# A change to a kernel

A Trainium2 kernel in raw Bass. Each change is traced through the code before it is run; then its result is given, and at the end why.

## The inputs

From the reference program:

~~~python
kernel_name = 'mk_cond_seq_d2_seqx_r2_0f648b'
~~~

The reference program's inputs, by name, type and shape:

~~~text
x: float32 [8, 512, 512]
fside_BxS_0: float32 [8, 512]
cond_1024: float32 [8, 512]
L0_cond_Wq: float32 [512, 512]
L0_cond_bq: float32 [512]
L0_cond_Wk: float32 [512, 512]
L0_cond_bk: float32 [512]
L0_cond_Wv: float32 [512, 512]
L0_cond_bv: float32 [512]
L0_cond_W1: float32 [512, 2048]
L0_cond_b1: float32 [2048]
L0_cond_W2: float32 [2048, 512]
L0_cond_b2: float32 [512]
L0_cond_Wc: float32 [1024, 3072]
L0_cond_bc: float32 [3072]
L0_cond_ln1_g: float32 [512]
L0_cond_ln1_b: float32 [512]
L0_cond_ln2_g: float32 [512]
L0_cond_ln2_b: float32 [512]
L1_cond_norm1_g: float32 [512]
L1_cond_norm1_b: float32 [512]
L1_cond_Wq: float32 [512, 512]
L1_cond_Wk: float32 [512, 512]
L1_cond_Wv: float32 [512, 512]
L1_cond_Wo: float32 [512, 512]
L1_cond_norm2_g: float32 [512]
L1_cond_norm2_b: float32 [512]
L1_cond_W1: float32 [512, 2048]
L1_cond_W2: float32 [2048, 512]
L1_cond_ada_W: float32 [512, 3072]
L1_cond_ada_b: float32 [3072]
~~~

## The kernel

This version passes the check below. Parts that the changes do not touch are left out, as marked.

~~~python
from contextlib import ExitStack
import concourse.bass as bass
import numpy as np
from concourse import mybir
F32 = mybir.dt.float32
F32R = mybir.dt.float32r
ACT = mybir.ActivationFunctionType
ALU = mybir.AluOpType
AX = mybir.AxisListType
B, S, D = 8, 512, 512
P = 128
KC = D // P
TT = S // P
FF = 4 * D
FC = FF // P
H = 16
HD = D // H
HG = P // HD
EPS = 1e-5
SCALE0 = float(D) ** -0.5
SCALE1 = float(HD) ** -0.5
PA, PB, PC, PD = range(4)
TURN_TRANSPOSES = [KC, KC, KC + 3 * H, KC]
W_UNITS = [6, FC, 8, FC]
W_FIRST = [0, 6, 6 + FC, 14 + FC]
def seq(phase, n):
    return n + B * phase
def transposes_before(phase, n):
    return KC + sum([KC * B, KC * B, (KC + 3 * H) * B][:phase]) + TURN_TRANSPOSES[phase] * n
QKV_BANK = [4, 5, 6, 7] + 2 * [4, 5, 2, 3]
N_CONST = 21
LN_STEPS = 14
MOD_STEPS = 16
T_ORDER = [(0, 0), (0, 1), (0, 2), (1, 0), (1, 1)]
for _h in range(H):
    T_ORDER += [x for x in ((_h + 2, 0), (_h + 2, 1), (_h + 1, 2)) if x[0] < H]
T_USE = {x: i for i, x in enumerate(T_ORDER)}
def build(nc, a):
    ctx = ExitStack()
    with ctx:
        def sb(name, shape, dt=F32):
            return ctx.enter_context(nc.sbuf_tensor(name, shape, dt))
        def sem(name):
            return ctx.enter_context(nc.semaphore(name))
        R = sb("pe_operands", [P, 40960], F32R)
        W_SLOT = 2048
        def r(at, *shape):
            ap = R[:, at:at + int(np.prod(shape))]
            return ap if len(shape) == 1 else ap.rearrange("p (a b) -> p a b", b=shape[-1])
        XH, XL = r(32768, KC, S), r(34816, KC, S)
        A_W = [[r(W_SLOT * (2 * w + part), KC, D) for part in range(2)] for w in range(3)]
        A_QH, A_QL, A_KH, A_KL, A_VH, A_VL, A_PH, A_PL = [r(12288 + 2048 * i, 4, 512) for i in range(8)]
        SLOT_OF = {PB: [(j + 14) % FC for j in range(FC)], PD: list(range(FC))}
# ... lines 54 to 56 left out
        HH = [r(36864 + 1024 * i, 512) for i in range(4)]
        HL = [r(36864 + 1024 * i + 512, 512) for i in range(4)]
        C_W = [[r(W_SLOT * (2 * w + part), KC, D) for part in range(2)] for w in range(4)]
        VS = r(16384, TT, H * 96)
        VSH = VS.rearrange("p t (h c) -> p t h c", c=96)
        QS = [r(22528 + 384 * i, TT, 96) for i in range(2)]
        KS = [r(23296 + 384 * i, TT, 96) for i in range(2)]
        QT = [r(24064 + 1024 * i, S) for i in range(3)]
        KT = [r(24576 + 1024 * i, S) for i in range(3)]
        PTH = [r(at, TT, S) for at in (27136, 36864)]
        PTL = [r(at, TT, S) for at in (29184, 38912)]
        OTH = [XH[:, k] for k in range(KC - 1)] + [r(31232, S)]
        OTL = [XL[:, k] for k in range(KC - 1)] + [r(31744, S)]
        MM = sb("minus_max_r", [P, 3, TT], F32R)
        ID_R = sb("identity_r", [P, P], F32R)
        F = sb("work", [P, 12288])
        def f(at, *shape):
            ap = F[:, at:at + int(np.prod(shape))]
            return ap if len(shape) == 1 else ap.rearrange("p (a b) -> p a b", b=shape[-1])
        XLN, Y, XRES = f(0, TT, D), f(2048, KC, S), f(4096, TT, D)
        TMP = [f(6144, 512), f(6656, 512)]
        GATE = f(7168, 512)
        A_P = f(7680, TT, S)
        A_VT = [f(9728, 512), f(10240, 512)]
        BV = f(10752, 512)
        HID = [f(7680 + 512 * i, 512) for i in range(4)]
        B2 = f(9728, 512)
        KF, QF = XLN, Y
        PE = [f(7680 + 512 * i, 512) for i in range(TT)]
        OA = [f(9728, 512), f(10240, 512)]
        ROT = [f(10752, 512), f(11264, 512)]
        SLD = [F[64 * (i % 2):64 * (i % 2) + 64, 10752 + 512 * (i // 2):11264 + 512 * (i // 2)] for i in range(4)]
        RC = f(11776, 512)
        STAGE = sb("weight_stage", [P, 2, 1024])
        STAGE_W = [F[:, 4096 * i:4096 * (i + 1)] for i in range(2)]
        GROW, GBIAS = F[0:B, 8192:10240], F[0:B, 10240:12288]
        COND_ROWS = F[0:B, 0:1024]
        VEC_ROWS = F[0:104, 1024:1152]
        ID_F = sb("identity", [P, P])
        MINUS_HALF = sb("minus_half", [P, TT])
        COS, SIN = sb("cos", [P, TT, HD]), sb("sin", [P, TT, HD])
        CT = sb("cond_T", [P, 8, B])
        ST_ = sb("silu_T", [P, 4, B])
        SE = sb("silu_exp", [P, 4, B])
        VEC = sb("vectors_T", [P, 104])
        MOD = sb("mod_T", [P, 4, 4, B])
        LN_SCALE = sb("ln_scale", [P, 4, KC, B])
        LN_SHIFT = sb("ln_shift", [P, 4, KC, B])
        STATS = sb("bn_stats", [P, TT, 6])
        MV = sb("mean_var", [P, TT, 2])
        VEPS, RSTD = sb("var_eps", [P, TT]), sb("rstd", [P, TT])
        MX, NB, SM, RS = sb("row_max", [P, 4]), sb("minus_scaled_max", [P, 4]), sb("row_sum", [P, 4]), sb("row_sum_inv", [P, 4])
        DEN = sb("denominators", [P, 2, HG, S // P])
        DENI = sb("denominators_inv", [P, 2, HG, S // P])
        MX1 = sb("row_max_heads", [P, 3, TT])
        PS = ctx.enter_context(nc.psum_tensor("psum", [P, 8, 512], F32))
        VECQ, VECK, VECB1 = 80, 84, 88
        x_mid = [nc.dram_tensor(f"x_after_{c}", (B, S, D), F32, kind="Internal").ap() for c in "abc"]
        gates_d = nc.dram_tensor("gates", (4, B, D), F32, kind="Internal").ap()
        den_rows, inv_rows = (nc.dram_tensor(x, (2, HG, S), F32, kind="Internal").ap() for x in ("denominator_rows", "inverse_rows"))
        x_in = [a["x"], *x_mid]
        x_out = [*x_mid, a["out"]]
        def tokens(ap, n):
            return ap[bass.ds(n, 1)].rearrange("o (t p) d -> p (o t) d", p=P)
        const_ld, vec_done, const_evac, consts = sem("const_loaded"), sem("const_transposed"), sem("const_evacuated"), sem("pool_consts")
        idr_rdy, silu_a = sem("identity_r_ready"), sem("silu_steps")
        modw_ld, modw_done = [sem("mod_weights_0"), sem("mod_weights_1")], sem("mod_products")
        mod_steps, gates_st = sem("mod_steps"), sem("gates_stored")
        gate_evac = sem("gate_evacuated")
        w_ld, w_split = [sem("weights_0"), sem("weights_1")], sem("weights_split")
        xln_ld, ln_v, ln_rstd = sem("ln_input_loaded"), sem("ln_steps"), sem("rstd_ready")
        t_done, t_evac = sem("transposed"), sem("transpose_evacuated")
# ... lines 129 to 131 left out
        row_ld = sem("bias_rows_loaded")
# ... lines 133 to 149 left out
        def since(eng, semaphore, value):
            if not isinstance(value, int) or value > 0:
                eng.wait_ge(semaphore, value)
# ... lines 153 to 160 left out
        def after(phase, n, last):
            if not last:
                return phase, n + 1
            return (phase + 1, 0) if phase < PD else None
# ... lines 165 to 171 left out
        def _(sp):
# ... lines 173 to 175 left out
            for name in ("bc", "ada_b", "ln1_g", "ln1_b", "ln2_g", "ln2_b", "n1_g", "n1_b", "n2_g", "n2_b", "bq", "bk", "b1"):
                rows = a[name].shape[0] // P
                sp.dma_start(VEC_ROWS[at:at + rows, :], a[name].rearrange("(r c) -> r c", c=P)).then_inc(const_ld, 16)
                at += rows
            sp.dma_start(COS[:], a["cos"].rearrange("(t p) d -> p t d", p=P)).then_inc(const_ld, 16)
            sp.dma_start(SIN[:], a["sin"].rearrange("(t p) d -> p t d", p=P)).then_inc(const_ld, 16)
            for g in range(4):
                src = a[("bc", "ada_b")[g // 2]][(0, 3, 2, 5)[g] * D:((0, 3, 2, 5)[g] + 1) * D]
                sp.dma_start(GBIAS[:, g * D:(g + 1) * D], src.partition_broadcast(B)).then_inc(const_ld, 16)
            def load_unit(u):
                slot = u % 2
                since(sp, w_split, 2 * (u - 1))
                phase = max(p for p in range(4) if W_FIRST[p] <= u)
                j = u - W_FIRST[phase]
                if phase in (PA, PC):
                    w = a[(("Wq0", "Wk0", "Wv0"), ("Wq1", "Wk1", "Wv1", "Wo1"))[phase == PC][j // 2]]
                    src = w.rearrange("(k p) n -> p k n", p=P)[:, 2 * (j % 2):2 * (j % 2) + 2, :]
                    sp.dma_start(STAGE[:, slot, :].rearrange("p (k n) -> p k n", n=D), src).then_inc(w_ld[slot], 16)
                else:
                    w1, w2 = (a["W1_0"], a["W2_0"]) if phase == PB else (a["W1_1"], a["W2_1"])
                    sp.dma_start(STAGE[:, slot, 0:512].rearrange("p (k n) -> p k n", n=P),
                                 w1.rearrange("(k p) n -> p k n", p=P)[:, :, j * P:(j + 1) * P]).then_inc(w_ld[slot], 16)
                    sp.dma_start(STAGE[:, slot, 512:1024], w2[j * P:(j + 1) * P, :]).then_inc(w_ld[slot], 16)
            for blk in range(12):
                slot = blk % 2
                if blk == 0:
                    sp.wait_ge(const_evac, 3)
                since(sp, modw_done, blk - 1)
                w = a["Wc"] if blk < 6 else a["ada_W"]
                k = 8 if blk < 6 else 4
                sp.dma_start(STAGE_W[slot][:, 0:k * D].rearrange("p (k n) -> p k n", n=D),
                             w.rearrange("(k p) n -> p k n", p=P)[:, :, (blk % 6) * D:(blk % 6 + 1) * D]).then_inc(modw_ld[slot], 16)
                if blk < 2:
                    load_unit(blk)
            sp.wait_ge(gate_evac, 4)
            sp.dma_start(gates_d.rearrange("g b d -> b g d"), GROW.rearrange("b (g d) -> b g d", d=D)).then_inc(gates_st, 16)
            def load_ln(phase, n):
                if phase > PA:
                    since(sp, stored, 16 * (seq(phase - 1, n) + 1))
                first = isinstance(n, int) and n == 0
                if phase == PC and not first:
                    sp.wait_ge(c_stack, 4 * H * n)
                elif phase == PD and first:
                    sp.wait_ge(c_stack, 4 * H * B)
                elif first:
                    sp.wait_ge(t_done, transposes_before(phase - 1, B - 1))
                else:
                    sp.wait_ge(t_done, transposes_before(phase, n) - TURN_TRANSPOSES[phase])
                sp.dma_start(XLN, tokens(x_in[phase], n)).then_inc(xln_ld, 16)
            def load_residual(phase, n):
                turn = seq(phase, n)
                since(sp, stored, 16 * turn)
                sp.dma_start(XRES, tokens(x_in[phase], n)).then_inc(res_ld, 16)
                sp.dma_start(GATE, gates_d[phase, bass.ds(n, 1), :].rearrange("o d -> (o d)").partition_broadcast(P)).then_inc(gate_ld, 16)
            sp.wait_ge(modw_done, 12)
            for u in range(2, 6):
                load_unit(u)
            sp.dma_start(XLN, tokens(x_in[PA], 0)).then_inc(xln_ld, 16)
            sp.wait_ge(gates_st, 16)
            load_residual(PA, 0)
            sp.dma_start(BV, a["bv"].partition_broadcast(P)).then_inc(row_ld, 16)
            def denominators(n, h):
                g, q = h // HG, h % HG
                sp.wait_ge(c_ocp, H * n + h + 1)
                sp.dma_start(den_rows[g % 2, q:q + 1, :], SLD[h % 4][32:33, :]).then_inc(c_den[q], 16)
                if q == HG - 1:
                    since(sp, c_deni, KC * n + g - 1)
                    for s_ in c_den:
                        sp.wait_ge(s_, 16 * (KC * n + g + 1))
                    sp.dma_start(DEN[:, g % 2], den_rows[g % 2].rearrange("q (p i) -> p q i", i=S // P)).then_inc(c_dencp, 16)
                    sp.wait_ge(c_deni, KC * n + g + 1)
                    sp.dma_start(inv_rows[g % 2].rearrange("q (p i) -> p q i", i=S // P), DENI[:, g % 2]).then_inc(c_denst, 16)
                    sp.wait_ge(c_denst, 16 * (KC * n + g + 1))
                    since(sp, c_on, KC * n + g)
                    for r_ in range(HG):
                        sp.dma_start(RC[HD * r_:HD * r_ + HD], inv_rows[g % 2, r_].partition_broadcast(HD)).then_inc(c_rcld, 16)
            def body(phase, n, first, last):
# ... lines 253 to 258 left out
                        denominators(n, h)
                if nxt:
                    load_ln(*nxt)
                if phase == PC:
                    for h in range(11, H):
                        denominators(n, h)
                if first and phase in (PB, PD):
                    for j in range(6, FC):
                        load_unit(W_FIRST[phase] + j)
                if last and phase < PD:
                    for j in range(8 if phase == PB else 2):
                        load_unit(W_FIRST[phase + 1] + j)
                sp.wait_ge(res_done, TT * (seq(phase, n) + 1))
                sp.dma_start(tokens(x_out[phase], n), XRES).then_inc(stored, 16)
                if nxt:
                    load_residual(*nxt)
                if last and phase == PA:
                    sp.dma_start(B2, a["b2"].partition_broadcast(P)).then_inc(row_ld, 16)
            for phase in range(4):
                over_sequences(sp, body, phase)
# ... lines 279 to 333 left out
        def _(dve):
# ... lines 335 to 358 left out
            def split_square(phase, j):
                u = W_FIRST[phase] + j
                base = W_SLOT * 2 * (j // 2) + 1024 * (j % 2)
                split_unit(u, R[:, base:base + 1024], R[:, base + W_SLOT:base + W_SLOT + 1024], arrived[u])
            def split_chunk(phase, j):
                u = W_FIRST[phase] + j
                base = W_SLOT * SLOT_OF[phase][j]
                split_unit(u, R[:, base:base + 1024], R[:, base + 1024:base + 2048], arrived[u])
            for j in range(2):
                split_square(PA, j)
            steps = 0
            for layer in range(2):
                dve.wait_ge(modw_done, 6 * layer + 6)
                for half in range(2):
                    v0 = ((1, 4), (0, 3))[layer][half]
                    bias = VEC[:, 24 * layer + 4 * v0:24 * layer + 4 * v0 + 8]
                    dst = MOD[:, 2 * half:2 * half + 2].rearrange("p v f b -> p (v f) b")
                    src = PS[:, 1 + layer, 64 * half:64 * half + 64].rearrange("p (v b) -> p v b", b=B)
                    since(dve, mod_steps, steps)
                    dve.tensor_tensor(dst, src, bias.unsqueeze(2).broadcast_to([P, 8, B]), ALU.add).then_inc(mod_steps, 1)
                    steps += 1
                dve.wait_ge(mod_steps, steps)
                for half in range(2):
                    ln = 2 * layer + half
                    m_g, m_b = ((MOD[:, 2 * half], MOD[:, 2 * half + 1]), (MOD[:, 2 * half + 1], MOD[:, 2 * half]))[layer]
                    gain = VEC[:, 48 + 8 * ln:52 + 8 * ln].unsqueeze(2).broadcast_to([P, KC, B])
                    offset = VEC[:, 52 + 8 * ln:56 + 8 * ln].unsqueeze(2).broadcast_to([P, KC, B])
                    dve.scalar_tensor_tensor(LN_SCALE[:, ln], m_g, 1.0, gain, ALU.add, ALU.mult).then_inc(mod_steps, 1)
                    dve.scalar_tensor_tensor(LN_SHIFT[:, ln], m_g, 1.0, offset, ALU.add, ALU.mult).then_inc(mod_steps, 1)
                    steps += 2
                    dve.wait_ge(mod_steps, steps)
                    dve.tensor_tensor(LN_SHIFT[:, ln], LN_SHIFT[:, ln], m_b, ALU.add).then_inc(mod_steps, 1)
                    steps += 1
                for half in range(2):
                    g = 2 * layer + half
                    dve.tensor_tensor(GROW[:, g * D:(g + 1) * D], PS[0:B, 3 + g, :], GBIAS[:, g * D:(g + 1) * D],
                                      ALU.add).then_inc(gate_evac, 1)
            assert steps == MOD_STEPS
            for j in range(2, 6):
                split_square(PA, j)
            def ln_moments(turn, tiles):
                if tiles[0] == 0:
                    dve.wait_ge(xln_ld, 16 * (turn + 1))
                    since(dve, ln_v, LN_STEPS * turn)
                for t in tiles:
                    dve.bn_stats(STATS[:, t], XLN[:, t]).then_inc(ln_v, 1)
# ... lines 405 to 411 left out
            def ln_stats(turn):
                ln_moments(turn, range(TT))
                ln_variance(turn)
            def ln_norm(turn):
                dve.wait_ge(ln_rstd, turn + 1)
                for t in range(TT):
                    dve.tensor_scalar(XLN[:, t], XLN[:, t], MV[:, t, 0:1], RSTD[:, t:t + 1], ALU.subtract, ALU.mult).then_inc(ln_v, 1)
            def split_x(turn):
                for k in range(KC):
                    dve.wait_ge(xh_rdy, KC * turn + k + 1)
                    dve.tensor_tensor(XL[:, k], Y[:, k], XH[:, k].bitcast(F32), ALU.subtract).then_inc(xl_rdy, 1)
            def tmp_free(turn, t):
                since(dve, res_done, TT * turn + t - 1)
            ln_stats(0)
            ln_norm(0)
            split_x(0)
            def a_body(phase, n, first, last):
                turn = seq(phase, n)
                nxt = after(phase, n, last)
                for u in range(2 * KC):
                    hi, lo, vec = ((A_QH, A_QL, VECQ), (A_KH, A_KL, VECK))[u // KC]
                    k = u % KC
                    dve.wait_ge(a_qkh, 8 * n + u + 1)
                    dve.scalar_tensor_tensor(lo[:, k], PS[:, u % 4, :], VEC[:, vec + k:vec + k + 1], hi[:, k].bitcast(F32),
                                             ALU.add, ALU.subtract).then_inc(a_evac, 1)
                    if u == 2 and nxt:
                        ln_stats(seq(*nxt))
                    if u == 4 and nxt:
                        ln_norm(seq(*nxt))
                if first:
                    dve.wait_ge(row_ld, 16)
                for t in range(TT + 1):
                    if t < TT:
                        dve.wait_ge(a_qkv, 12 * n + 8 + t + 1)
                        since(dve, a_vlo, TT * n + t - 1)
                        dve.tensor_tensor(A_VT[t % 2], PS[:, t, :], BV, ALU.add).then_inc(a_evac, 1)
                    if t >= 1:
                        dve.wait_ge(a_vhi, TT * n + t)
                        dve.tensor_tensor(A_VL[:, t - 1], A_VT[(t - 1) % 2], A_VH[:, t - 1].bitcast(F32), ALU.subtract).then_inc(a_vlo, 1)
                since(dve, a_exp, TT * n)
                since(dve, a_mx, 8 * n)
                for s in range(TT):
                    dve.wait_ge(a_s, TT * n + s + 1)
                    dve.reduce_max(MX[:, s:s + 1], PS[:, s, :], AX.X).then_inc(a_mx, 1)
                    dve.wait_ge(a_mx, 8 * n + 2 * s + 1)
                    dve.tensor_scalar(NB[:, s:s + 1], MX[:, s:s + 1], -SCALE0, None, ALU.mult).then_inc(a_mx, 1)
                dve.wait_ge(a_exp, TT * n + TT)
                since(dve, tmp_rdy, TT * turn)
                dve.reciprocal(RS[:], SM[:]).then_inc(a_rs, 1)
                for s in range(TT):
                    dve.wait_ge(a_ppa, TT * n + s + 1)
                    dve.tensor_tensor(A_PL[:, s], PS[:, 4 + s % 2, :], A_PH[:, s].bitcast(F32), ALU.subtract).then_inc(a_ppe, 1)
                if last:
                    for j in range(2):
                        split_chunk(PB, j)
                if nxt:
                    split_x(seq(*nxt))
                dve.wait_ge(gate_ld, 16 * (turn + 1))
                dve.wait_ge(a_rs, n + 1)
                for s in range(TT):
                    dve.wait_ge(a_pv, TT * n + s + 1)
                    tmp_free(turn, s)
                    dve.scalar_tensor_tensor(TMP[s % 2], PS[:, s, :], RS[:, s:s + 1], GATE, ALU.mult, ALU.mult).then_inc(tmp_rdy, 1)
            def mlp_body(phase, n, first, last):
                turn = seq(phase, n)
                nxt = after(phase, n, last)
                for j in range(FC):
# ... lines 479 to 647 left out
        def _(act):
            act.wait_ge(const_evac, 1)
            act.activation(SE[:], CT[:, 4:8], ACT.Exp, scale=-1.0).then_inc(silu_a, 1)
            def evacuate_y(phase, n):
                turn = seq(phase, n)
                since(act, xl_rdy, KC * turn)
                for k in range(KC):
                    act.wait_ge(t_done, transposes_before(phase, n) - KC + k + 1)
                    act.activation(Y[:, k], PS[:, 6 + k % 2, :], ACT.Identity,
                                   scale=LN_SCALE[:, phase, k, bass.ds(n, 1)], bias=LN_SHIFT[:, phase, k, bass.ds(n, 1)]).then_inc(y_rdy, 1)
            def split_x(phase, n, prev):
                turn = seq(phase, n)
                for k in range(KC):
                    if prev:
                        operand_free(act, *prev, k)
                    act.wait_ge(y_rdy, KC * turn + k + 1)
                    act.activation(XH[:, k], Y[:, k], ACT.Identity).then_inc(xh_rdy, 1)
            act.wait_ge(mod_steps, MOD_STEPS)
            evacuate_y(PA, 0)
            split_x(PA, 0, None)
            def a_body(phase, n, first, last):
                nxt = after(phase, n, last)
                since(act, a_s, TT * n)
                for u in range(2 * KC):
                    hi, vec = ((A_QH, VECQ), (A_KH, VECK))[u // KC]
                    k = u % KC
                    act.wait_ge(a_qkv, 12 * n + u + 1)
                    act.activation(hi[:, k], PS[:, u % 4, :], ACT.Identity, bias=VEC[:, vec + k:vec + k + 1]).then_inc(a_qkh, 1)
                since(act, a_pv, TT * n)
                for t in range(TT):
                    act.wait_ge(a_evac, 12 * n + 8 + t + 1)
                    act.activation(A_VH[:, t], A_VT[t % 2], ACT.Identity).then_inc(a_vhi, 1)
                if nxt:
                    evacuate_y(*nxt)
                since(act, a_rs, n)
                for s in range(TT):
                    act.wait_ge(a_mx, 8 * n + 2 * s + 2)
                    act.activation(A_P[:, s], PS[:, s, :], ACT.Exp, bias=NB[:, s:s + 1], scale=SCALE0,
                                   accum_out=SM[:, s:s + 1]).then_inc(a_exp, 1)
                for s in range(TT):
                    act.wait_ge(a_pp, TT * n + s + 1)
                    act.activation(A_PH[:, s], PS[:, 4 + s % 2, :], ACT.Identity).then_inc(a_ppa, 1)
                if nxt:
                    split_x(*nxt, (phase, n))
            def mlp_body(phase, n, first, last):
                nxt = after(phase, n, last)
                for j in range(FC):
                    act.wait_ge(m_up[phase], FC * n + j + 1)
                    since(act, m_lo[phase], FC * n + j - 3)
                    if first and phase == PD and j == 0:
                        act.wait_ge(c_pl, 64 * B)
                    bias = VEC[:, VECB1 + j:VECB1 + j + 1] if phase == PB else 0.0
                    act.activation(HID[j % 4], PS[:, 4 + j % 2, :], ACT.Gelu, bias=bias).then_inc(m_gelu[phase], 1)
                    act.wait_ge(m_gelu[phase], FC * n + j + 1)
                    since(act, m_down[phase], FC * n + j - 3)
                    act.activation(HH[j % 4], HID[j % 4], ACT.Identity).then_inc(m_hi[phase], 1)
                    if j == 10 and nxt:
                        evacuate_y(*nxt)
                if nxt:
                    split_x(*nxt, (phase, n))
                if phase == PB:
                    for t in range(TT):
                        act.wait_ge(tmp_rdy, TT * seq(phase, n) + t + 1)
                        act.activation(TMP[t % 2], TMP[t % 2], ACT.Gelu).then_inc(b_gelu, 1)
# ... lines 712 to 784 left out
        def _(pe):
            def product(out, x, w, start, stop):
                (xh, xl), (wh, wl) = x, w
                pe.matmul(out, xh, wh, start=start, stop=False)
                pe.matmul(out, xh, wl, start=False, stop=False)
                return pe.matmul(out, xl, wh, start=False, stop=stop)
            pe.wait_ge(const_ld, 16 * N_CONST)
            pe.wait_ge(consts, 3)
            for k in range(8):
                pe.transpose(PS[:, 0, B * k:B * k + B], COND_ROWS[:, P * k:P * k + P], ID_F[0:B, 0:B])
            pe.transpose(PS[:, 0, 64:168], VEC_ROWS, ID_F[0:104, 0:104]).then_inc(vec_done, 1)
            pe.wait_ge(const_evac, 3)
            seen = [0, 0]
            for blk in range(12):
                layer, v = blk // 6, blk % 6
                slot, kn = blk % 2, (8, 4)[layer]
                seen[slot] += 16
                pe.wait_ge(modw_ld[slot], seen[slot])
                c = CT if layer == 0 else ST_
                w = STAGE_W[slot][:, 0:kn * D].rearrange("p (k n) -> p k n", n=D)
                is_gate = v in ((0, 3), (2, 5))[layer]
                if is_gate:
                    g = 2 * layer + (v > 2)
                    for k in range(kn):
                        mm = pe.matmul(PS[0:B, 3 + g, :], c[:, k, :], w[:, k, :], start=k == 0, stop=k == kn - 1)
                else:
                    at = [x for x in range(6) if x not in ((0, 3), (2, 5))[layer]].index(v)
                    for fc in range(KC):
                        o = PS[:, 1 + layer, 32 * at + B * fc:32 * at + B * fc + B]
                        for k in range(kn):
                            mm = pe.matmul(o, w[:, k, P * fc:P * fc + P], c[:, k, :], start=k == 0, stop=k == kn - 1)
                mm.then_inc(modw_done, 1)
            def transpose_x(phase, n):
                turn = seq(phase, n)
                pe.wait_ge(ln_v, LN_STEPS * (turn + 1))
                for k in range(KC):
                    since(pe, y_rdy, KC * turn + k - 1)
                    for t in range(TT):
                        mm = pe.transpose(PS[:, 6 + k % 2, P * t:P * t + P], XLN[:, t, P * k:P * k + P], ID_F[:])
                    mm.then_inc(t_done, 1)
            pe.wait_ge(gate_evac, 4)
            transpose_x(PA, 0)
            def a_body(phase, n, first, last):
                turn = seq(phase, n)
                nxt = after(phase, n, last)
                if first:
                    pe.wait_ge(w_split, 2 * W_FIRST[PB])
                for u in range(2 * KC):
                    fc = u % KC
                    if u < 4:
                        since(pe, tmp_rdy, TT * (turn - 1) + u + 1)
                    else:
                        pe.wait_ge(a_evac, 12 * n + u - 3)
                    wh, wl = A_W[u // KC]
                    for k in range(KC):
                        if u == 0:
                            pe.wait_ge(xl_rdy, KC * turn + k + 1)
                        cols = slice(P * fc, P * fc + P)
                        mm = product(PS[:, u % 4, :], (wh[:, k, cols], wl[:, k, cols]), (XH[:, k], XL[:, k]), k == 0, k == KC - 1)
                    mm.then_inc(a_qkv, 1)
                for t in range(TT):
                    pe.wait_ge(a_evac, 12 * n + 8 + t - 3)
                    wh, wl = A_W[2]
                    for k in range(KC):
                        cols = slice(P * t, P * t + P)
                        mm = product(PS[:, t, :], (XH[:, k, cols], XL[:, k, cols]), (wh[:, k], wl[:, k]), k == 0, k == KC - 1)
                    mm.then_inc(a_qkv, 1)
                for s in range(TT):
                    pe.wait_ge(a_evac, 12 * n + 8 + s + 1)
                    for k in range(KC):
                        cols = slice(P * s, P * s + P)
                        mm = product(PS[:, s, :], (A_QH[:, k, cols], A_QL[:, k, cols]), (A_KH[:, k], A_KL[:, k]), k == 0, k == KC - 1)
                    mm.then_inc(a_s, 1)
                    if s == 1 and nxt:
                        transpose_x(*nxt)
                def transpose_p(s):
                    pe.wait_ge(a_exp, TT * n + s + 1)
                    since(pe, a_ppe, TT * n + s - 1)
                    for t in range(TT):
                        mm = pe.transpose(PS[:, 4 + s % 2, P * t:P * t + P], A_P[:, s, P * t:P * t + P], ID_F[:])
                    mm.then_inc(a_pp, 1)
                def attend(s):
                    pe.wait_ge(a_ppe, TT * n + s + 1)
                    if s == 0:
                        pe.wait_ge(a_vlo, TT * n + TT)
                    for t in range(TT):
                        cols = slice(P * t, P * t + P)
                        mm = product(PS[:, s, :], (A_PH[:, s, cols], A_PL[:, s, cols]), (A_VH[:, t], A_VL[:, t]), t == 0, t == TT - 1)
                    mm.then_inc(a_pv, 1)
                transpose_p(0)
                transpose_p(1)
                for s in range(TT):
                    attend(s)
                    if s + 2 < TT:
                        transpose_p(s + 2)
            def mlp_body(phase, n, first, last):
                turn = seq(phase, n)
                nxt = after(phase, n, last)
                def up(j):
# ... lines 884 to 1058 left out
_INS = {
# ... lines 1060 to 1073 left out
def kernel(**inputs):
# ... lines 1075 to 1079 left out
    a = {n[3:]: nc.dram_tensor(n, v.shape, F32, kind="ExternalInput").ap() for n, v in arrays.items()}
    a["out"] = nc.dram_tensor("out_x", (B, S, D), F32, kind="ExternalOutput").ap()
# ... lines 1082 to 1085 left out
~~~

## The check

Each version is built for the chip and then run in the instruction-level simulator with its race detector on. The run must end, and the outputs must be finite and agree with the reference within bounds. A version can fail by a data race, a semaphore race, a deadlock, NaN or inf, wrong values, a read of memory that it has not written, or a refusal by the build. The simulator fills memory that was never written with NaN and refuses most reads of bytes that still belong to an earlier tile.

## Change 1, to the kernel above

~~~diff
--- before.py
+++ after.py
@@ -28,9 +28,12 @@
 def transposes_before(phase, n):
     return KC + sum([KC * B, KC * B, (KC + 3 * H) * B][:phase]) + TURN_TRANSPOSES[phase] * n
 QKV_BANK = [4, 5, 6, 7] + 2 * [4, 5, 2, 3]
-N_CONST = 21
+N_CONST = 17
 LN_STEPS = 14
-MOD_STEPS = 16
+MOD_LOADS = [(1,), (2,), (0,), (4,), (5,), (3,), (6, 7), (8, 9), (10, 11)]
+MOD_SCALE, MOD_SHIFT, MOD_GATE = [1, 4, 7, 10], [2, 5, 6, 9], [0, 3, 8, 11]
+MOD_GATE_LOAD = [2, 5, 7, 8]
+MOD_LN_AFTER = {1: 0, 4: 1, 6: 2, 8: 3}
 T_ORDER = [(0, 0), (0, 1), (0, 2), (1, 0), (1, 1)]
 for _h in range(H):
     T_ORDER += [x for x in ((_h + 2, 0), (_h + 2, 1), (_h + 1, 2)) if x[0] < H]
@@ -42,6 +45,7 @@
             return ctx.enter_context(nc.sbuf_tensor(name, shape, dt))
         def sem(name):
             return ctx.enter_context(nc.semaphore(name))
+        arena_at = -(-nc.sbuf_base // 32) * 32
         R = sb("pe_operands", [P, 40960], F32R)
         W_SLOT = 2048
         def r(at, *shape):
@@ -88,10 +92,11 @@
         SLD = [F[64 * (i % 2):64 * (i % 2) + 64, 10752 + 512 * (i // 2):11264 + 512 * (i // 2)] for i in range(4)]
         RC = f(11776, 512)
         STAGE = sb("weight_stage", [P, 2, 1024])
-        STAGE_W = [F[:, 4096 * i:4096 * (i + 1)] for i in range(2)]
-        GROW, GBIAS = F[0:B, 8192:10240], F[0:B, 10240:12288]
-        COND_ROWS = F[0:B, 0:1024]
-        VEC_ROWS = F[0:104, 1024:1152]
+        STAGE_W = [nc.alloc_sbuf_tensor_at(f"conditioning_weights_{i}", [P, 4096], F32, offset=arena_at + 4 * at)[:]
+                   for i, at in enumerate((28672, 36864))]
+        COND_ROWS = F[0:B, 7680:8704]
+        VEC_ROWS = F[0:104, 8704:8832]
+        GATE_ROWS = sb("gate_rows", [KC * B, P])
         ID_F = sb("identity", [P, P])
         MINUS_HALF = sb("minus_half", [P, TT])
         COS, SIN = sb("cos", [P, TT, HD]), sb("sin", [P, TT, HD])
@@ -99,7 +104,7 @@
         ST_ = sb("silu_T", [P, 4, B])
         SE = sb("silu_exp", [P, 4, B])
         VEC = sb("vectors_T", [P, 104])
-        MOD = sb("mod_T", [P, 4, 4, B])
+        MOD = sb("mod_T", [P, 12, KC * B])
         LN_SCALE = sb("ln_scale", [P, 4, KC, B])
         LN_SHIFT = sb("ln_shift", [P, 4, KC, B])
         STATS = sb("bn_stats", [P, TT, 6])
@@ -121,8 +126,8 @@
         const_ld, vec_done, const_evac, consts = sem("const_loaded"), sem("const_transposed"), sem("const_evacuated"), sem("pool_consts")
         idr_rdy, silu_a = sem("identity_r_ready"), sem("silu_steps")
         modw_ld, modw_done = [sem("mod_weights_0"), sem("mod_weights_1")], sem("mod_products")
-        mod_steps, gates_st = sem("mod_steps"), sem("gates_stored")
-        gate_evac = sem("gate_evacuated")
+        mod_evac, mod_steps = sem("mod_evacuated"), sem("scale_shift_steps")
+        gate_t, gate_evac, gates_st = sem("gate_transposed"), sem("gate_evacuated"), sem("gates_stored")
         w_ld, w_split = [sem("weights_0"), sem("weights_1")], sem("weights_split")
         xln_ld, ln_v, ln_rstd = sem("ln_input_loaded"), sem("ln_steps"), sem("rstd_ready")
         t_done, t_evac = sem("transposed"), sem("transpose_evacuated")
@@ -179,9 +184,6 @@
                 at += rows
             sp.dma_start(COS[:], a["cos"].rearrange("(t p) d -> p t d", p=P)).then_inc(const_ld, 16)
             sp.dma_start(SIN[:], a["sin"].rearrange("(t p) d -> p t d", p=P)).then_inc(const_ld, 16)
-            for g in range(4):
-                src = a[("bc", "ada_b")[g // 2]][(0, 3, 2, 5)[g] * D:((0, 3, 2, 5)[g] + 1) * D]
-                sp.dma_start(GBIAS[:, g * D:(g + 1) * D], src.partition_broadcast(B)).then_inc(const_ld, 16)
             def load_unit(u):
                 slot = u % 2
                 since(sp, w_split, 2 * (u - 1))
@@ -196,19 +198,16 @@
                     sp.dma_start(STAGE[:, slot, 0:512].rearrange("p (k n) -> p k n", n=P),
                                  w1.rearrange("(k p) n -> p k n", p=P)[:, :, j * P:(j + 1) * P]).then_inc(w_ld[slot], 16)
                     sp.dma_start(STAGE[:, slot, 512:1024], w2[j * P:(j + 1) * P, :]).then_inc(w_ld[slot], 16)
-            for blk in range(12):
-                slot = blk % 2
-                if blk == 0:
-                    sp.wait_ge(const_evac, 3)
-                since(sp, modw_done, blk - 1)
-                w = a["Wc"] if blk < 6 else a["ada_W"]
-                k = 8 if blk < 6 else 4
-                sp.dma_start(STAGE_W[slot][:, 0:k * D].rearrange("p (k n) -> p k n", n=D),
-                             w.rearrange("(k p) n -> p k n", p=P)[:, :, (blk % 6) * D:(blk % 6 + 1) * D]).then_inc(modw_ld[slot], 16)
-                if blk < 2:
-                    load_unit(blk)
-            sp.wait_ge(gate_evac, 4)
-            sp.dma_start(gates_d.rearrange("g b d -> b g d"), GROW.rearrange("b (g d) -> b g d", d=D)).then_inc(gates_st, 16)
+            def load_mod(i):
+                since(sp, modw_done, i - 1)
+                blk, width = MOD_LOADS[i][0], D * len(MOD_LOADS[i])
+                w, k = (a["Wc"], 8) if blk < 6 else (a["ada_W"], 4)
+                sp.dma_start(STAGE_W[i % 2].rearrange("p (k n) -> p k n", n=width),
+                             w.rearrange("(k p) n -> p k n", p=P)[:, :, (blk % 6) * D:(blk % 6) * D + width]).then_inc(modw_ld[i % 2], 16)
+            def store_gate(g):
+                sp.wait_ge(gate_evac, g + 1)
+                sp.dma_start(gates_d[g].rearrange("b (f c) -> (b f) c", c=P), GATE_ROWS[:]).then_inc(gates_st, 16)
+                sp.wait_ge(gates_st, 16 * (g + 1))
             def load_ln(phase, n):
                 if phase > PA:
                     since(sp, stored, 16 * (seq(phase - 1, n) + 1))
@@ -226,14 +225,15 @@
                 turn = seq(phase, n)
                 since(sp, stored, 16 * turn)
                 sp.dma_start(XRES, tokens(x_in[phase], n)).then_inc(res_ld, 16)
+                if not isinstance(turn, int) or turn > 0:
+                    load_gate(phase, n)
+            def load_gate(phase, n):
                 sp.dma_start(GATE, gates_d[phase, bass.ds(n, 1), :].rearrange("o d -> (o d)").partition_broadcast(P)).then_inc(gate_ld, 16)
-            sp.wait_ge(modw_done, 12)
-            for u in range(2, 6):
+            sp.dma_start(XLN, tokens(x_in[PA], 0)).then_inc(xln_ld, 16)
+            for i in range(2):
+                load_mod(i)
+            for u in range(4):
                 load_unit(u)
-            sp.dma_start(XLN, tokens(x_in[PA], 0)).then_inc(xln_ld, 16)
-            sp.wait_ge(gates_st, 16)
-            load_residual(PA, 0)
-            sp.dma_start(BV, a["bv"].partition_broadcast(P)).then_inc(row_ld, 16)
             def denominators(n, h):
                 g, q = h // HG, h % HG
                 sp.wait_ge(c_ocp, H * n + h + 1)
@@ -259,6 +259,21 @@
                         denominators(n, h)
                 if nxt:
                     load_ln(*nxt)
+                if first and phase == PA:
+                    for u in range(4, 6):
+                        load_unit(u)
+                    sp.dma_start(BV, a["bv"].partition_broadcast(P)).then_inc(row_ld, 16)
+                    for i in range(2, 4):
+                        load_mod(i)
+                    load_residual(PA, 0)
+                    store_gate(0)
+                    load_gate(PA, 0)
+                    load_mod(4)
+                if last and phase == PA:
+                    load_mod(7)
+                    load_mod(8)
+                    for g in range(1, 4):
+                        store_gate(g)
                 if phase == PC:
                     for h in range(11, H):
                         denominators(n, h)
@@ -272,6 +287,9 @@
                 sp.dma_start(tokens(x_out[phase], n), XRES).then_inc(stored, 16)
                 if nxt:
                     load_residual(*nxt)
+                if first and phase == PA:
+                    for i in range(5, 7):
+                        load_mod(i)
                 if last and phase == PA:
                     sp.dma_start(B2, a["b2"].partition_broadcast(P)).then_inc(row_ld, 16)
             for phase in range(4):
@@ -364,38 +382,27 @@
                 u = W_FIRST[phase] + j
                 base = W_SLOT * SLOT_OF[phase][j]
                 split_unit(u, R[:, base:base + 1024], R[:, base + 1024:base + 2048], arrived[u])
-            for j in range(2):
-                split_square(PA, j)
-            steps = 0
-            for layer in range(2):
-                dve.wait_ge(modw_done, 6 * layer + 6)
-                for half in range(2):
-                    v0 = ((1, 4), (0, 3))[layer][half]
-                    bias = VEC[:, 24 * layer + 4 * v0:24 * layer + 4 * v0 + 8]
-                    dst = MOD[:, 2 * half:2 * half + 2].rearrange("p v f b -> p (v f) b")
-                    src = PS[:, 1 + layer, 64 * half:64 * half + 64].rearrange("p (v b) -> p v b", b=B)
-                    since(dve, mod_steps, steps)
-                    dve.tensor_tensor(dst, src, bias.unsqueeze(2).broadcast_to([P, 8, B]), ALU.add).then_inc(mod_steps, 1)
-                    steps += 1
-                dve.wait_ge(mod_steps, steps)
-                for half in range(2):
-                    ln = 2 * layer + half
-                    m_g, m_b = ((MOD[:, 2 * half], MOD[:, 2 * half + 1]), (MOD[:, 2 * half + 1], MOD[:, 2 * half]))[layer]
+            def evacuate_mod(i):
+                dve.wait_ge(modw_done, i + 1)
+                for x, blk in enumerate(MOD_LOADS[i]):
+                    dst = MOD[:, blk].rearrange("p (b f) -> p f b", f=KC) if blk in MOD_GATE else MOD[:, blk].rearrange("p (f b) -> p f b", b=B)
+                    mm = dve.tensor_tensor(dst, PS[:, 4 + i % 2, KC * B * x:KC * B * (x + 1)].rearrange("p (f b) -> p f b", b=B),
+                                           VEC[:, 4 * blk:4 * blk + 4].unsqueeze(2).broadcast_to([P, KC, B]), ALU.add)
+                    mm.then_inc(mod_evac, 1)
+                if i in MOD_LN_AFTER:
+                    ln = MOD_LN_AFTER[i]
+                    m_g, m_b = (MOD[:, m[ln]].rearrange("p (f b) -> p f b", b=B) for m in (MOD_SCALE, MOD_SHIFT))
                     gain = VEC[:, 48 + 8 * ln:52 + 8 * ln].unsqueeze(2).broadcast_to([P, KC, B])
                     offset = VEC[:, 52 + 8 * ln:56 + 8 * ln].unsqueeze(2).broadcast_to([P, KC, B])
+                    dve.wait_ge(mod_evac, sum(len(x) for x in MOD_LOADS[:i + 1]))
                     dve.scalar_tensor_tensor(LN_SCALE[:, ln], m_g, 1.0, gain, ALU.add, ALU.mult).then_inc(mod_steps, 1)
                     dve.scalar_tensor_tensor(LN_SHIFT[:, ln], m_g, 1.0, offset, ALU.add, ALU.mult).then_inc(mod_steps, 1)
-                    steps += 2
-                    dve.wait_ge(mod_steps, steps)
+                    dve.wait_ge(mod_steps, 3 * ln + 2)
                     dve.tensor_tensor(LN_SHIFT[:, ln], LN_SHIFT[:, ln], m_b, ALU.add).then_inc(mod_steps, 1)
-                    steps += 1
-                for half in range(2):
-                    g = 2 * layer + half
-                    dve.tensor_tensor(GROW[:, g * D:(g + 1) * D], PS[0:B, 3 + g, :], GBIAS[:, g * D:(g + 1) * D],
-                                      ALU.add).then_inc(gate_evac, 1)
-            assert steps == MOD_STEPS
-            for j in range(2, 6):
-                split_square(PA, j)
+            def evacuate_gate(g):
+                dve.wait_ge(gate_t, g + 1)
+                since(dve, gates_st, 16 * g)
+                dve.tensor_copy(GATE_ROWS[:], PS[0:KC * B, 4 + MOD_GATE_LOAD[g] % 2, 256:256 + P]).then_inc(gate_evac, 1)
             def ln_moments(turn, tiles):
                 if tiles[0] == 0:
                     dve.wait_ge(xln_ld, 16 * (turn + 1))
@@ -424,7 +431,13 @@
                 since(dve, res_done, TT * turn + t - 1)
             ln_stats(0)
             ln_norm(0)
+            for i in range(2):
+                evacuate_mod(i)
+            for j in range(2):
+                split_square(PA, j)
             split_x(0)
+            for j in range(2, 4):
+                split_square(PA, j)
             def a_body(phase, n, first, last):
                 turn = seq(phase, n)
                 nxt = after(phase, n, last)
@@ -434,10 +447,17 @@
                     dve.wait_ge(a_qkh, 8 * n + u + 1)
                     dve.scalar_tensor_tensor(lo[:, k], PS[:, u % 4, :], VEC[:, vec + k:vec + k + 1], hi[:, k].bitcast(F32),
                                              ALU.add, ALU.subtract).then_inc(a_evac, 1)
-                    if u == 2 and nxt:
+                    if first and u in (3, 5):
+                        split_square(PA, (u + 5) // 2)
+                    if last and u == 3:
+                        evacuate_mod(5)
+                    if last and u == 5:
+                        evacuate_gate(1)
+                        evacuate_mod(6)
+                    if u == 6 and nxt:
                         ln_stats(seq(*nxt))
-                    if u == 4 and nxt:
-                        ln_norm(seq(*nxt))
+                if nxt:
+                    ln_norm(seq(*nxt))
                 if first:
                     dve.wait_ge(row_ld, 16)
                 for t in range(TT + 1):
@@ -448,6 +468,10 @@
                     if t >= 1:
                         dve.wait_ge(a_vhi, TT * n + t)
                         dve.tensor_tensor(A_VL[:, t - 1], A_VT[(t - 1) % 2], A_VH[:, t - 1].bitcast(F32), ALU.subtract).then_inc(a_vlo, 1)
+                if first:
+                    evacuate_mod(2)
+                if last:
+                    evacuate_mod(7)
                 since(dve, a_exp, TT * n)
                 since(dve, a_mx, 8 * n)
                 for s in range(TT):
@@ -455,6 +479,13 @@
                     dve.reduce_max(MX[:, s:s + 1], PS[:, s, :], AX.X).then_inc(a_mx, 1)
                     dve.wait_ge(a_mx, 8 * n + 2 * s + 1)
                     dve.tensor_scalar(NB[:, s:s + 1], MX[:, s:s + 1], -SCALE0, None, ALU.mult).then_inc(a_mx, 1)
+                    if first and s == 1:
+                        evacuate_gate(0)
+                    if last and s == 1:
+                        evacuate_gate(2)
+                        evacuate_mod(8)
+                    if last and s == 2:
+                        evacuate_gate(3)
                 dve.wait_ge(a_exp, TT * n + TT)
                 since(dve, tmp_rdy, TT * turn)
                 dve.reciprocal(RS[:], SM[:]).then_inc(a_rs, 1)
@@ -462,6 +493,7 @@
                     dve.wait_ge(a_ppa, TT * n + s + 1)
                     dve.tensor_tensor(A_PL[:, s], PS[:, 4 + s % 2, :], A_PH[:, s].bitcast(F32), ALU.subtract).then_inc(a_ppe, 1)
                 if last:
+                    dve.wait_ge(modw_done, len(MOD_LOADS))
                     for j in range(2):
                         split_chunk(PB, j)
                 if nxt:
@@ -472,6 +504,9 @@
                     dve.wait_ge(a_pv, TT * n + s + 1)
                     tmp_free(turn, s)
                     dve.scalar_tensor_tensor(TMP[s % 2], PS[:, s, :], RS[:, s:s + 1], GATE, ALU.mult, ALU.mult).then_inc(tmp_rdy, 1)
+                if first:
+                    evacuate_mod(3)
+                    evacuate_mod(4)
             def mlp_body(phase, n, first, last):
                 turn = seq(phase, n)
                 nxt = after(phase, n, last)
@@ -651,6 +686,8 @@
             def evacuate_y(phase, n):
                 turn = seq(phase, n)
                 since(act, xl_rdy, KC * turn)
+                if isinstance(n, int) and n == 0:
+                    act.wait_ge(mod_steps, 3 * phase + 3)
                 for k in range(KC):
                     act.wait_ge(t_done, transposes_before(phase, n) - KC + k + 1)
                     act.activation(Y[:, k], PS[:, 6 + k % 2, :], ACT.Identity,
@@ -662,7 +699,6 @@
                         operand_free(act, *prev, k)
                     act.wait_ge(y_rdy, KC * turn + k + 1)
                     act.activation(XH[:, k], Y[:, k], ACT.Identity).then_inc(xh_rdy, 1)
-            act.wait_ge(mod_steps, MOD_STEPS)
             evacuate_y(PA, 0)
             split_x(PA, 0, None)
             def a_body(phase, n, first, last):
@@ -677,14 +713,14 @@
                 for t in range(TT):
                     act.wait_ge(a_evac, 12 * n + 8 + t + 1)
                     act.activation(A_VH[:, t], A_VT[t % 2], ACT.Identity).then_inc(a_vhi, 1)
-                if nxt:
-                    evacuate_y(*nxt)
                 since(act, a_rs, n)
                 for s in range(TT):
                     act.wait_ge(a_mx, 8 * n + 2 * s + 2)
                     act.activation(A_P[:, s], PS[:, s, :], ACT.Exp, bias=NB[:, s:s + 1], scale=SCALE0,
                                    accum_out=SM[:, s:s + 1]).then_inc(a_exp, 1)
                 for s in range(TT):
+                    if s == 2 and nxt:
+                        evacuate_y(*nxt)
                     act.wait_ge(a_pp, TT * n + s + 1)
                     act.activation(A_PH[:, s], PS[:, 4 + s % 2, :], ACT.Identity).then_inc(a_ppa, 1)
                 if nxt:
@@ -794,26 +830,20 @@
                 pe.transpose(PS[:, 0, B * k:B * k + B], COND_ROWS[:, P * k:P * k + P], ID_F[0:B, 0:B])
             pe.transpose(PS[:, 0, 64:168], VEC_ROWS, ID_F[0:104, 0:104]).then_inc(vec_done, 1)
             pe.wait_ge(const_evac, 3)
-            seen = [0, 0]
-            for blk in range(12):
-                layer, v = blk // 6, blk % 6
-                slot, kn = blk % 2, (8, 4)[layer]
-                seen[slot] += 16
-                pe.wait_ge(modw_ld[slot], seen[slot])
-                c = CT if layer == 0 else ST_
-                w = STAGE_W[slot][:, 0:kn * D].rearrange("p (k n) -> p k n", n=D)
-                is_gate = v in ((0, 3), (2, 5))[layer]
-                if is_gate:
-                    g = 2 * layer + (v > 2)
+            def mod_products(i):
+                pe.wait_ge(modw_ld[i % 2], 16 * (i // 2 + 1))
+                since(pe, mod_evac, sum(len(x) for x in MOD_LOADS[:max(i - 1, 0)]))
+                width, kn = D * len(MOD_LOADS[i]), (8, 4)[i > 5]
+                w = STAGE_W[i % 2].rearrange("p (k n) -> p k n", n=width)
+                for f in range(width // P):
                     for k in range(kn):
-                        mm = pe.matmul(PS[0:B, 3 + g, :], c[:, k, :], w[:, k, :], start=k == 0, stop=k == kn - 1)
-                else:
-                    at = [x for x in range(6) if x not in ((0, 3), (2, 5))[layer]].index(v)
-                    for fc in range(KC):
-                        o = PS[:, 1 + layer, 32 * at + B * fc:32 * at + B * fc + B]
-                        for k in range(kn):
-                            mm = pe.matmul(o, w[:, k, P * fc:P * fc + P], c[:, k, :], start=k == 0, stop=k == kn - 1)
+                        mm = pe.matmul(PS[:, 4 + i % 2, B * f:B * f + B], w[:, k, P * f:P * f + P], (CT if i < 6 else ST_)[:, k, :],
+                                       start=k == 0, stop=k == kn - 1)
                 mm.then_inc(modw_done, 1)
+            def transpose_gate(g):
+                i = MOD_GATE_LOAD[g]
+                pe.wait_ge(mod_evac, sum(len(x) for x in MOD_LOADS[:i + 1]))
+                pe.transpose(PS[0:KC * B, 4 + i % 2, 256:256 + P], MOD[:, MOD_GATE[g]], ID_F[:]).then_inc(gate_t, 1)
             def transpose_x(phase, n):
                 turn = seq(phase, n)
                 pe.wait_ge(ln_v, LN_STEPS * (turn + 1))
@@ -822,14 +852,20 @@
                     for t in range(TT):
                         mm = pe.transpose(PS[:, 6 + k % 2, P * t:P * t + P], XLN[:, t, P * k:P * k + P], ID_F[:])
                     mm.then_inc(t_done, 1)
-            pe.wait_ge(gate_evac, 4)
             transpose_x(PA, 0)
+            for i in range(2):
+                mod_products(i)
             def a_body(phase, n, first, last):
                 turn = seq(phase, n)
                 nxt = after(phase, n, last)
-                if first:
-                    pe.wait_ge(w_split, 2 * W_FIRST[PB])
                 for u in range(2 * KC):
+                    if first and u in (0, 4):
+                        pe.wait_ge(w_split, u + 4)
+                    if last and u == 2:
+                        mod_products(5)
+                    if last and u == 4:
+                        transpose_gate(1)
+                        mod_products(6)
                     fc = u % KC
                     if u < 4:
                         since(pe, tmp_rdy, TT * (turn - 1) + u + 1)
@@ -842,24 +878,37 @@
                         cols = slice(P * fc, P * fc + P)
                         mm = product(PS[:, u % 4, :], (wh[:, k, cols], wl[:, k, cols]), (XH[:, k], XL[:, k]), k == 0, k == KC - 1)
                     mm.then_inc(a_qkv, 1)
+                if first:
+                    pe.wait_ge(w_split, 2 * W_FIRST[PB])
                 for t in range(TT):
+                    if last and t == 3:
+                        mod_products(7)
                     pe.wait_ge(a_evac, 12 * n + 8 + t - 3)
                     wh, wl = A_W[2]
                     for k in range(KC):
                         cols = slice(P * t, P * t + P)
                         mm = product(PS[:, t, :], (XH[:, k, cols], XL[:, k, cols]), (wh[:, k], wl[:, k]), k == 0, k == KC - 1)
                     mm.then_inc(a_qkv, 1)
+                if first:
+                    mod_products(2)
                 for s in range(TT):
                     pe.wait_ge(a_evac, 12 * n + 8 + s + 1)
                     for k in range(KC):
                         cols = slice(P * s, P * s + P)
                         mm = product(PS[:, s, :], (A_QH[:, k, cols], A_QL[:, k, cols]), (A_KH[:, k], A_KL[:, k]), k == 0, k == KC - 1)
                     mm.then_inc(a_s, 1)
-                    if s == 1 and nxt:
-                        transpose_x(*nxt)
+                    if first and s == 0:
+                        transpose_gate(0)
+                    if last and s == 0:
+                        transpose_gate(2)
+                        mod_products(8)
+                    if last and s == 1:
+                        transpose_gate(3)
                 def transpose_p(s):
                     pe.wait_ge(a_exp, TT * n + s + 1)
                     since(pe, a_ppe, TT * n + s - 1)
+                    if s == 0 and (first or last):
+                        pe.wait_ge(gate_evac, 1 if first else 4)
                     for t in range(TT):
                         mm = pe.transpose(PS[:, 4 + s % 2, P * t:P * t + P], A_P[:, s, P * t:P * t + P], ID_F[:])
                     mm.then_inc(a_pp, 1)
@@ -873,10 +922,15 @@
                     mm.then_inc(a_pv, 1)
                 transpose_p(0)
                 transpose_p(1)
+                if nxt:
+                    transpose_x(*nxt)
                 for s in range(TT):
                     attend(s)
                     if s + 2 < TT:
                         transpose_p(s + 2)
+                if first:
+                    mod_products(3)
+                    mod_products(4)
             def mlp_body(phase, n, first, last):
                 turn = seq(phase, n)
                 nxt = after(phase, n, last)
~~~

### Trace

1. The hunks in order.
 - Constants: `N_CONST` goes 21 to 17; `MOD_STEPS` goes; load tables for nine loads come in.
 - Memory: `STAGE_W` moves from `F` to fixed addresses inside `R` (elements 28672 and 36864); `COND_ROWS`, `VEC_ROWS` move to `F` 7680..8832; `GATE_ROWS` [32,128] is new; `MOD` becomes [P,12,32].
 - Semaphores: `mod_evac`, `gate_t` are new.
 - SP: gate bias loads go; `load_mod`, `store_gate`, `load_gate` replace the up-front loop and are spread over phase A.
 - DVE: `evacuate_mod`, `evacuate_gate` replace the block; `ln_stats(0)`, `ln_norm(0)` now come first.
 - ACT: the wait on all `MOD_STEPS` becomes `mod_steps >= 3 * phase + 3` inside `evacuate_y`; its place in `a_body` moves.
 - PE: `mod_products`, `transpose_gate` use PSUM banks 4 and 5; `transpose_x(PA, 0)` loses `pe.wait_ge(gate_evac, 4)` and comes before the first products; `transpose_x(*nxt)` moves after `transpose_p(1)`.

2. Count of constant loads. The printed names are 13, plus COS and SIN, making 15; with the old four gate biases that is 19, so the left-out lines 173 to 175 must hold two more for the passing 21. Now 15 + 2 = 17, equal to the new `N_CONST`.

3. Does `STAGE_W` hit a live part of `R` in phase A? `A_PL` ends at 12288 + 8*2048 = 28672, and `XH`, `XL` fill 32768..36864. The slots cover 28672..32768 and 36864..40960, both unused by A. The next user of the first is chunk 0 of PB (slot 14, 28672), written after `dve.wait_ge(modw_done, len(MOD_LOADS))`. That assumes `R` starts at `arena_at`, which the line just before its allocation sets up.

4. Space, in bytes per partition, since the sum is near 224 KiB. `R` 163840, `F` 49152, `STAGE` 8192: 221184. The two identities 1024, `MM` 48, `MINUS_HALF` 16, COS and SIN 1024, CT/ST/SE 512, `VEC` 416, `MOD` 1536, LN_SCALE and LN_SHIFT 1024, STATS/MV/VEPS/RSTD 160, the four row statistics 64, DEN and DENI 256, MX1 48, GATE_ROWS 512: 6640. The total is 227824 against 229376 active, leaving 1552 before padding. The earlier total of 226288 already exceeded 208 KiB and built, so the full 16 KiB scratch is not charged here. The start value of `sbuf_base` is not printed; no overflow is shown.

5. Do the new tables name the right blocks? The old layer 0 used v1, v2 and v4, v5 as gain and shift; layer 1 used 7 as gain with 6 as shift, and 10 with 9. `MOD_SCALE` [1,4,7,10] and `MOD_SHIFT` [2,5,6,9] agree, and gates 0, 3, 8, 11 agree. Loads 0 to 5 are k = 8 by 512, loads 6 to 8 are k = 4 by 1024; each fills 4096 elements. Gate columns stored as `(b f)` match the store's `b (f c) -> (b f) c`.

6. Start-up, with the engines run by hand. SP loads XLN, then `load_mod(0)`, `load_mod(1)` with no wait (values -1 and 0), then units 0 and 1; units 2 and 3 wait on `w_split` 2 and 4. DVE runs `ln_stats(0)`, `ln_norm(0)`, so `ln_v` can reach 14 (the `ln_variance` body and the `rstd` engine are left out, and neither depends visibly on the modulation). DVE then enters `evacuate_mod(0)` and stops at `dve.wait_ge(modw_done, 1)`.

7. PE, after the constant transposes and `const_evac` 3, enters `transpose_x(PA, 0)` with turn 0. It passes `pe.wait_ge(ln_v, LN_STEPS * (turn + 1))`. The loop has `since(pe, y_rdy, KC * turn + k - 1)`: k = 0 gives -1 and k = 1 gives 0, both skipped; k = 2 gives 1, so PE waits for `y_rdy >= 1`. By now `t_done` is at most 2.

8. Who raises `y_rdy` to 1? On the printed lines, only ACT in `evacuate_y`, with `.then_inc(y_rdy, 1)`. ACT calls `evacuate_y(PA, 0)`; n is the int 0, so the new line `act.wait_ge(mod_steps, 3 * phase + 3)` demands `mod_steps >= 3` before the first `activation`. `since(act, xl_rdy, 0)` is skipped.

9. Who raises `mod_steps` to 3? `evacuate_mod(1)` on DVE, since `MOD_LN_AFTER` maps load 1 to layer norm 0: two `scalar_tensor_tensor` and one `tensor_tensor`. It stands behind `modw_done >= 1` and then `>= 2`. `modw_done` is raised only by `mm.then_inc(modw_done, 1)` in `mod_products`, and PE's first calls are `for i in range(2): mod_products(i)`, printed after `transpose_x(PA, 0)`.

10. Can PE get past its wait to reach those products? A semaphore wait holds the engine's instruction stream. The Trainium skill says TensorE's queue may pull weight loads ahead of in-flight matmuls, while the matmuls themselves start and complete in program order. So no product can issue ahead of the wait. The cycle is closed: PE waits for `y_rdy`, ACT for `mod_steps`, DVE for `modw_done`, which PE gives only later. No left-out line plausibly breaks it, since Y evacuation is ACT's and its guard is printed.

11. Why did the former order not close this loop? All twelve products preceded `transpose_x(PA, 0)` and `mod_steps` was completed from them, so ACT was free to drain banks 6 and 7 when PE reached k = 2. The move of the transposes to the front took that away.

12. Remaining places, briefly. Banks 4 and 5 are shared by products and gate transposes. `mod_products(2)` in the first turn precedes `transpose_p(0)`, guarded by `gate_evac` 1. Products 3 and 4 follow `attend(3)`, after every `a_ppe` of that turn. In the last turn `gate_evac` 4 guards the probability transposes. GATE has a separate load after `store_gate(0)`, whose `gates_st` wait orders DRAM. COND_ROWS overlaps `A_P`, which is written only after PE has long passed the constant transposes.

13. Weighing. Every schedule reaches the cycle of steps 7 to 9 in the first few instructions, before any output is stored, and nothing seen earlier would stop the run. The space margin of step 4 is the only competing risk. The run is expected to stop with PE, ACT and DVE waiting on each other.

Verdict before the run: it deadlocks (chance of passing: 2 in 100).

### Result

The version deadlocked.

~~~text
DeadlockException: Deadlock detected!
simulate(): machine quiescent with 53 timeline(s) still parked — deadlock:
  core 0 I-1663: parked on SemWait { wait: SyncWait { sync_type: semaphore, id: 108, ant_name: Some("mod_products"), wait_mode: sem_ge_imm, wait_value: Some(1), wait_reg: None }, receive_overhead_ns: 7 }
  core 0 I-4923: parked on SemWait { wait: SyncWait { sync_type: semaphore, id: 110, ant_name: Some("scale_shift_steps"), wait_mode: sem_ge_imm, wait_value: Some(3), wait_reg: None }, receive_overhead_ns: 4 }
  core 0 I-775: parked on SemWait { wait: SyncWait { sync_type: semaphore, id: 118, ant_name: Some("ln_steps"), wait_mode: sem_ge_imm, wait_value: Some(24), wait_reg: None }, receive_overhead_ns: 35 }
[cut]
~~~

## Trying a fix

Steps 7 to 9 found it: `mod_products` at 1 is DVE's wait in `evacuate_mod(0)`, and `scale_shift_steps` at 3 is ACT's. The cut message shows no `y_rdy` line. PE must issue both first products before `transpose_x(PA, 0)`; dropping ACT's guard would expose unfinished scales.

~~~diff
--- before.py
+++ after.py
@@ -853,7 +853,7 @@
                         mm = pe.transpose(PS[:, 6 + k % 2, P * t:P * t + P], XLN[:, t, P * k:P * k + P], ID_F[:])
                     mm.then_inc(t_done, 1)
-            transpose_x(PA, 0)
             for i in range(2):
                 mod_products(i)
+            transpose_x(PA, 0)
             def a_body(phase, n, first, last):
                 turn = seq(phase, n)
~~~

Products 0 and 1 need only their two loads, which SP issues without a wait, and the constants. DVE can then bring `mod_steps` to 3 and ACT can drain banks 6 and 7. No count or space total changes. Later loads, gate transposes and evacuations, traced through the first and last turn, form no printed cycle, and banks 4 and 5 stay guarded. The remaining risk is a race or an unprinted dependency that the early stop hid. Chance of passing: 82 in 100.

The patched version passed the check.

The pass confirms that issuing products 0 and 1 first opens the cycle and that the early stop hid no later fault which the check finds; the patched version was not run on a chip. It cures the fault. The cause's "must issue both first products before `transpose_x(PA, 0)`" is too strong: k = 0 and 1 skip the guard, so products placed before k = 2 would also do. The patch gives up transposing those two blocks while the modulation weights load.

## Why change 1 failed

The rule, from the code: an engine stopped at a wait cannot issue the later instruction which that wait needs. Before the change, all twelve products preceded the transposes on PE. The Trainium skill's overview gives each engine one instruction stream, and its TensorE page keeps matmuls in program order, so a chip would hang too (not run).

The trace in hindsight. The forecast before the first run was right, and steps 7 to 9 decided it. Step 2's two unprinted constant loads and step 6's view of `ln_variance` and the rstd code rested on left-out lines; step 10's "No left-out line plausibly breaks it" was a guess. The failing run settles the last two: DVE had reached `evacuate_mod(0)`, past the `ln_rstd` wait of `ln_norm(0)`, and the loop stayed closed. The build settles step 4's space doubt. The pass bears out the count of 17 and step 12's reading of banks 4 and 5 and of the gate path. The cut message does not show PE's own wait on `y_rdy`, but the code prints it and the pass after the reorder supports it.

To carry over. When work is reordered on one engine, follow each wait of the moved block, bank-reuse guards included, back to its incrementer, and check that the chain does not return to an instruction later on the same engine.
